# Attention block followed by a gated squared-ReLU MLP with layer norms

A Trainium2 kernel in Tile, and a series of changes to it. Each change is traced through the code, then its result is given.

The kernel first folds `expert_w` with `fc2_w`, then normalises blocks of 512 rows and computes q, k and v as matmuls over float32r high and low parts, three products per chunk through `Pass3`. The attention loop takes one query block per trip: `scores` fills score tiles and a running maximum, `softmax` exponentiates two key chunks per step and keeps a running row sum, `values` accumulates in PSUM, and `finish` reduces the sum with matmuls against `ones`. The last phase computes the MLP with seven block products in place of eight and adds the normalised result to the residual. Tiles come from tagged pools such as `"u"` with 14 slots. Tile derives every semaphore from the reads and writes of each tile, and `tc.manual_schedule()` wraps the last phase and all of the first but its last block.

## The inputs

The reference program's inputs, by name, type and shape:

~~~text
L0_attn_x: float32 [2, 2048, 1024]
L0_attn_Wqkv: float32 [1024, 768]
L0_attn_bqkv: float32 [768]
L0_attn_Wo: float32 [256, 1024]
L0_attn_bo: float32 [1024]
L0_ffn_gate_w: float32 [1024, 8]
L0_ffn_up_w: float32 [1024, 2048]
L0_ffn_down_w: float32 [2048, 1024]
L0_ffn_fc1_w: float32 [1024, 512]
L0_ffn_fc2_w: float32 [512, 1024]
L0_ffn_expert_w: float32 [512, 512]
L0_ffn_ln_gamma: float32 [1024]
L0_ffn_ln_beta: float32 [1024]
~~~

## The kernel

This version passes the check below.

~~~python
from contextlib import ExitStack
import concourse.bass as bass
import concourse.tile as tile
from concourse import mybir
from concourse.bass import ds, ts
from concourse.masks import make_identity
from concourse._compat import with_exitstack
FP = mybir.dt.float32
FR = mybir.dt.float32r
AF = mybir.ActivationFunctionType
ALU = mybir.AluOpType
AX = mybir.AxisListType
PSUM = bass.MemoryType.PSUM
DRAM = bass.MemoryType.DRAM
P = 128
SQ = 32
W = 512
U = 2048
LN_EPS = 1e-5
@with_exitstack
def kernel_body(
    ctx: ExitStack,
    tc: tile.TileContext,
    x: bass.AP,
    Wqkv: bass.AP,
    bqkv: bass.AP,
    Wo: bass.AP,
    bo: bass.AP,
    gate_w: bass.AP,
    up_w: bass.AP,
    down_w: bass.AP,
    fc1_w: bass.AP,
    fc2_w: bass.AP,
    expert_w: bass.AP,
    ln_gamma: bass.AP,
    ln_beta: bass.AP,
    out: bass.AP,
):
    nc = tc.nc
    B, S, C = x.shape
    D = C // 4
    INT = up_w.shape[1]
    LAT = fc1_w.shape[1]
    NE = gate_w.shape[1]
    NT = B * S
    NCC = C // P
    NDC = D // P
    NIC = INT // P
    NLC = LAT // P
    NKC = S // P
    NB = W // P
    NBLK = NT // W
    BPB = S // W
    SC = 1.0 / float(D) ** 0.5
    xf = x.flatten_outer_dims()
    of = out.flatten_outer_dims()
    const = ctx.enter_context(tc.tile_pool(name="const", bufs=1))
    small = ctx.enter_context(tc.tile_pool(name="small", bufs=3))
    up = ctx.enter_context(tc.tile_pool(name="unit", bufs=14))
    rp = ctx.enter_context(tc.tile_pool(name="row", bufs=9))
    hp = ctx.enter_context(tc.tile_pool(name="half", bufs=4))
    dram = ctx.enter_context(tc.tile_pool(name="dram", bufs=1, space=DRAM))
    psa = ctx.enter_context(tc.tile_pool(name="psa", bufs=4, space=PSUM))
    psb = ctx.enter_context(tc.tile_pool(name="psb", bufs=2, space=PSUM))
    psc = ctx.enter_context(tc.tile_pool(name="psc", bufs=2, space=PSUM))
    ex_guards = [tc.tile_pool(name=f"ex{a}", bufs=3) for a in "vk"]
    ex = {a: g.__enter__() for a, g in zip("vk", ex_guards)}
    def unit(name, dtype=FR):
        return up.tile([P, U], dtype, tag="u", name=name)
    def ex_unit(name, dtype=FR):
        return ex[name[0]].tile([P, U], dtype, tag="u", name=name)
    def row(name):
        return rp.tile([P, C], FP, tag="r", name=name)
    def half(name):
        return hp.tile([P, W], FP, tag="h", name=name)
    def bank(pool, name):
        return pool.tile([P, W], FP, tag="b", name=name)
    def f32(t):
        return t.bitcast(FP)
    ident = const.tile([P, P], FP, name="ident")
    make_identity(nc, ident)
    eps = const.tile([P, 1], FP, name="eps")
    nc.vector.memset(eps, LN_EPS)
    ones = const.tile([P, 1], FP, name="ones")
    nc.vector.memset(ones, 1.0)
    bqk_sb = const.tile([P, 2 * NDC], FP, name="bqk_sb")
    bv_sb = half("bv")[:, :D]
    gate = const.tile([P, NCC, 2 * NE], FR, name="gate")
    x1 = [dram.tile([W, C], FP, name=f"x1_{i}") for i in range(NBLK)]
    q_d = [dram.tile([P, C], FP, name=f"q_d{i}") for i in range(NBLK)]
    k_d = {i: dram.tile([P, U], FP, name=f"k_d{i}") for i in range(BPB, NBLK)}
    v_d = {i: dram.tile([P, U], FP, name=f"v_d{i}") for i in range(BPB, NBLK)}
    fc2e = dram.tile([LAT, C], FP, name="fc2e")
    class Pass3:
        def __init__(self, ps, n):
            self.ps, self.n, self.i, self.on = ps, 3 * n, 0, False
        def more(self):
            self.n, self.on = 2 * self.n, True
        def add(self, lhs, rhs):
            (lh, ll), (rh, rl) = lhs, rhs
            for a, b in ((lh, rh), (ll, rh), (lh, rl)):
                nc.tensor.matmul(
                    self.ps,
                    lhsT=a,
                    rhs=b,
                    start=self.i == 0,
                    stop=self.i == self.n - 1,
                    skip_group_check=self.on,
                )
                self.i += 1
    def split(t, hi, lo, eng=nc.vector):
        nc.scalar.copy(hi, t)
        eng.tensor_tensor(lo, t, f32(hi), ALU.subtract)
    late_ops = []
    def split_late(t, hi, lo):
        nc.scalar.copy(hi, t)
        late_ops.append(lambda: nc.vector.tensor_tensor(lo, t, f32(hi), ALU.subtract))
    def flush():
        for f in late_ops:
            f()
        late_ops.clear()
    def load(name, src):
        t = unit(name, FP)
        nc.sync.dma_start(out=t.rearrange("p (a b) -> p a b", b=src.shape[-1]), in_=src)
        return name, t
    def split_unit(name, t, eng=nc.vector):
        hi, lo = unit(name + "_h"), unit(name + "_l")
        split(t, hi, lo, eng)
        return hi, lo
    def cols(w, i, n):
        return w.rearrange("(c p) i -> p c i", p=P)[:, :, ts(i, n)]
    def ln_stats(parts, st=None):
        if st is None:
            st = small.tile([P, C // W, 6], FP, tag="st", name="st")
        for h, part in enumerate(parts):
            if part is not None:
                nc.vector.bn_stats(st[:, h, :], part)
        mv = small.tile([P, 2], FP, tag="mv", name="mv")
        nc.vector.bn_aggr(mv, st.rearrange("p a b -> p (a b)"))
        sd = small.tile([P, 1], FP, tag="sd", name="sd")
        nc.scalar.activation(sd, mv[:, 1:2], AF.Sqrt, bias=eps)
        return mv[:, 0:1], sd
    def inverse(sd):
        rs = small.tile([P, 1], FP, tag="rs", name="rs")
        nc.vector.reciprocal(rs, sd)
        return rs
    def load_row(src, q=nc.sync):
        r = row("xrow")
        q.dma_start(out=r, in_=src)
        return r
    def norm_row(r, q=nc.gpsimd):
        return norm_write(r, row_stats(r), q)
    def row_stats(r):
        return ln_stats([r[:, ts(h, W)] for h in range(C // W)])
    def normalise(r, stats):
        mean, sd = stats
        nc.vector.tensor_scalar(r, r, mean, inverse(sd), ALU.subtract, ALU.mult)
    def norm_write(r, stats, q=nc.gpsimd):
        normalise(r, stats)
        return transpose_write(r, q)
    def transpose_write(r, q=nc.gpsimd):
        b = row("xblk")
        nc.vector.transpose(
            b.rearrange("p (q k i) -> p q k i", q=P // SQ, i=SQ),
            r.rearrange("p (k i q) -> p q k i", k=NCC, i=SQ),
        )
        d = dram.tile([P, C], FP, tag="xt", name="xt_d", bufs=8)
        q.dma_start(out=d, in_=b)
        return d
    def fetch_tile(d, q=nc.gpsimd):
        xt = row("xt")
        q.dma_start(
            out=xt.rearrange("p (a f) -> p a f", a=P // SQ),
            in_=d.rearrange("(a i) (q f) -> (i q) a f", i=SQ, q=P // SQ),
        )
        return xt
    def split_tile(xt, t, xT):
        xv = xt.rearrange("p (a k j) -> p k a j", k=NCC, j=SQ)
        for g in range(NCC // 4):
            hi, lo = (
                v.rearrange("p (c n) -> p c n", n=W)[:, :, ts(t, P)].rearrange(
                    "p c (a j) -> p c a j", j=SQ
                )
                for v in xT[g]
            )
            split(xv[:, ts(g, 4)], hi, lo)
    def split_x(xts, half, t, X, split=split):
        xv = xts[t].rearrange("p (a k j) -> p k a j", k=NCC, j=SQ)[:, ts(half, NCC // 2)]
        hi, lo = (
            v.rearrange("p (c n) -> p c n", n=W)[:, :, ts(t, P)].rearrange(
                "p c (a j) -> p c a j", j=SQ
            )
            for v in X
        )
        split(xv, hi, lo)
    class Moments:
        def __init__(self, v, kind):
            self.v, self.kind = v, kind
            s1 = self.new("s1")
            self.nm = self.new("nm")
            nc.scalar.activation(self.junk(), v, AF.Identity, accum_out=s1)
            nc.scalar.mul(self.nm, s1, -1.0 / C)
        def new(self, a):
            return small.tile([P, 1], FP, tag=self.kind + a, name=a)
        def junk(self):
            return half("junk").bitcast(mybir.dt.bfloat16)
        def second(self):
            s2 = self.new("s2")
            self.sd = self.new("sd")
            nc.scalar.activation(self.junk(), self.v, AF.Square, bias=self.nm, accum_out=s2)
            nc.scalar.activation(self.sd, s2, AF.Sqrt, scale=1.0 / C, bias=eps)
        def inverse(self):
            rs = self.new("rs")
            nc.vector.reciprocal(rs, self.sd)
            return rs
        def normalise(self):
            rs, nb = self.inverse(), self.new("nb")
            nc.vector.tensor_tensor(nb, self.nm, rs, ALU.mult)
            nc.scalar.activation(self.v, self.v, AF.Identity, scale=rs, bias=nb)
    class Stats(Moments):
        def __init__(self, v):
            self.v, self.kind = v, "n"
            mean, self.sd = row_stats(v)
            self.nm = self.new("nm")
            nc.vector.tensor_scalar(self.nm, mean, -1.0, None, ALU.mult)
        def second(self):
            pass
    class NormBlock:
        def __init__(self, rows):
            self.rows, self.x, self.d, self.m = rows, [], [], []
        def step(self, t):
            rows, m = self.rows, self.m
            if t == 0:
                m += [Moments(rows[0], "n"), Stats(rows[1])]
                m[0].second()
                m[0].normalise()
                m.append(Moments(rows[2], "n"))
                m[2].second()
            if t + 1 < NB:
                m[t + 1].normalise()
            if t < NB:
                self.d.append(transpose_write(rows[t]))
                if t == 0:
                    m.append(Stats(rows[3]))
            if t:
                self.x.append(fetch_tile(self.d[t - 1]))
    def transpose_tile(r, t, xT):
        for g in range(NCC // 4):
            pt = bank(psc, "pt")
            for j in range(4):
                nc.tensor.transpose(pt[:, ts(j, P)], r[:, ts(4 * g + j, P)], ident)
            hi, lo = (v.rearrange("p (c n) -> p c n", n=W)[:, :, ts(t, P)] for v in xT[g])
            split(pt.rearrange("p (c n) -> p c n", n=P), hi, lo)
    def load_block(src, n, q=nc.sync):
        return [load_row(src[ds(n * W + t * P, P), :], q) for t in range(NB)]
    def new_xT(n):
        return [(unit(f"xh{n}_{g}"), unit(f"xl{n}_{g}")) for g in range(NCC // 4)]
    def x_chunk(xT, c, sl=slice(0, W)):
        return tuple(v.rearrange("p (c n) -> p c n", n=W)[:, c % 4, sl] for v in xT[c // 4])
    def piece(pr, c, n, sl):
        return tuple(v.rearrange("p (c n) -> p c n", n=n)[:, c, sl] for v in pr)
    NK = (NIC + NLC) // 2
    HU, HL, HC = INT // 2, LAT // 2, C // 2
    tsum = {}
    def as_piece(t, s):
        return t.rearrange("p (c n) -> p c n", n=P) if s == 0 else t
    def quarter(s, a, b):
        if s == 0:
            return [w[ts(a, HC), ts(b, n)] for w, n in ((up_w, HU), (fc1_w, HL))]
        return [w[ts(a, n), ts(b, HC)] for w, n in ((down_w, HU), (fc2e, HL))]
    def sum_tile(s, q):
        if (s, q) not in tsum:
            shapes = [(HC, n) if s == 0 else (n, HC) for n in (HU, HL)]
            tsum[s, q] = [
                dram.tile(list(sh), FP, name="wt_{}_{}_{}".format(len(tsum), s, i))
                for i, sh in enumerate(shapes)
            ]
        return tsum[s, q]
    FIRST = {1: (0, 1), 2: (1, 1), 3: (0, 1), 4: (1, 0)}
    SUMS = [(s, q) for s in range(2) for q in (1, 3, 2, 4)]
    COPIES = SUMS + [(s, q) for s in range(2) for q in ((0, 0), (1, 0), (1, 1))]
    ADDS = dict(zip((4, 5, 6, 8, 9, 10, 11, 13), SUMS))
    last = [None]
    def sum_step(i):
        s, q = COPIES[i]
        for o, t in zip(sum_tile(s, q), quarter(s, *FIRST.get(q, q))):
            nc.gpsimd.dma_start(out=o, in_=t)
        if i in ADDS:
            s, q = ADDS[i]
            if q % 2:
                terms = quarter(s, *((0, 0) if q == 1 else (1, 1)))
            else:
                terms = sum_tile(s, q // 2)
            for o, t in zip(sum_tile(s, q), terms):
                nc.gpsimd.dma_start(out=o, in_=t, accum_op=ALU.add, max_dma_last_dim=4096)
    kv = {}
    def hl(t):
        return t.rearrange("p (s n) -> p s n", s=2)
    def qkv_block(n, wqkv, xT, parts, after):
        keep = n < BPB
        units = {a: (unit if n == BPB - 1 else ex_unit)(f"{a}{n}") for a in "kv"}
        if keep:
            kv[n] = [units["k"], units["v"]]
        got = {}
        def v_tile(t):
            pm = bank(psa, "pv")
            if t % 2 == 0:
                got["v"] = half("v")
            acc = Pass3(pm[:, :D], NCC)
            for c in range(NCC):
                acc.add(x_chunk(xT, c, ts(t, P)), piece(wqkv[2], c, D, slice(0, D)))
            vt = got["v"][:, ts(t % 2, D)]
            nc.vector.tensor_tensor(vt, pm[:, :D], bv_sb, ALU.add)
            flush()
            split_late(vt, *(hl(units["v"])[:, s, ts(t, D)] for s in range(2)))
        def qk_chunk(a, dc):
            i = "qk".index(a)
            pm = bank(psa, "pq")
            acc = Pass3(pm, NCC)
            for c in range(NCC):
                acc.add(piece(wqkv[i], c, D, ts(dc, P)), x_chunk(xT, c))
            bias = bqk_sb[:, i * NDC + dc : i * NDC + dc + 1]
            flush()
            if a == "q":
                if dc == 0:
                    got["q"] = row("q")
                nc.scalar.activation(got["q"][:, ts(dc, W)], pm, AF.Identity, bias=bias)
            else:
                h, l = (hl(units[a])[:, s, ts(dc, W)] for s in range(2))
                nc.scalar.activation(h, pm, AF.Identity, bias=bias)
                nc.vector.scalar_tensor_tensor(l, pm, bias, f32(h), ALU.add, ALU.subtract)
        for j, (a, i) in enumerate(parts):
            v_tile(i) if a == "v" else qk_chunk(a, i)
            if (a, i) == ("q", NDC - 1):
                nc.gpsimd.dma_start(out=q_d[n], in_=got["q"])
            after(j)
        flush()
        if not keep:
            for a, d in (("k", k_d), ("v", v_d)):
                nc.gpsimd.dma_start(out=d[n], in_=f32(units[a]))
    order = list(range(BPB, NBLK)) + list(range(BPB))
    def begin(wqkv, xT):
        ew, f2_0 = (unit(a, FP) for a in ("ew", "f2_0"))
        ev = ew.rearrange("p (c n) -> p c n", n=LAT)
        for i in range(NLC):
            nc.sync.dma_start(out=ev[:, :, ts(i, P)], in_=cols(expert_w, i, P))
        for i in range(NLC):
            nc.sync.dma_start(out=f2_0[:, ts(i, W)], in_=fc2_w[ts(i, P), 0:W])
        f2 = [f2_0]
        first = load_block(xf, order[0])
        f2.append(load("f2_1", cols(fc2_w, 1, W))[1])
        ws = {i: load(f"w{i}", cols(Wqkv, i, D)) for i in (2, 0)}
        rows = load_block(xf, order[1])
        ws[1] = load("w1", cols(Wqkv, 1, D))
        nc.gpsimd.dma_start(out=bqk_sb, in_=bqkv[0 : 2 * D].rearrange("(f p) -> p f", p=P))
        nc.gpsimd.dma_start(out=bv_sb, in_=bqkv[2 * D : 3 * D].partition_broadcast(P))
        eh, el = unit("eh"), unit("el")
        for mc in range(NLC):
            pt = bank(psc, "pt")
            for lc in range(NLC):
                nc.tensor.transpose(pt[:, ts(lc, P)], ew[:, ds(lc * LAT + mc * P, P)], ident)
            split(pt, eh[:, ts(mc, LAT)], el[:, ts(mc, LAT)])
        def split_f2(h, eng):
            f2h, f2l = unit(f"f2h{h}"), unit(f"f2l{h}")
            for mc in range(NLC):
                split(f2[h][:, ts(mc, W)], f2h[:, ts(mc, W)], f2l[:, ts(mc, W)], eng)
            return f2h, f2l
        def fold(f2hl, first=None):
            accs = [Pass3(bank(psa, "pf"), NLC) for _ in range(NLC)]
            for mc in range(NLC):
                if first:
                    first(mc)
                for lc in range(NLC):
                    accs[lc].add(
                        piece((eh, el), mc, LAT, ts(lc, P)), piece(f2hl, mc, W, slice(0, W))
                    )
            return accs
        def folded(h, accs):
            r = unit(f"fold{h}", FP)
            for lc in range(NLC):
                nc.scalar.copy(r[:, ts(lc, W)], accs[lc].ps)
            return r
        accs = fold(split_f2(0, nc.vector))
        stats = [row_stats(first[0])]
        for t in range(NB):
            if t + 1 < NB:
                stats.append(row_stats(first[t + 1]))
            normalise(first[t], stats[t])
            if t == 0:
                f2hl = split_f2(1, nc.gpsimd)
            elif t == 2:
                wqkv[2] = split_unit(*ws[2], nc.gpsimd)
        r = [folded(0, accs)]
        r.append(folded(1, fold(f2hl, lambda t: transpose_tile(first[t], t, xT))))
        wqkv[0] = split_unit(*ws[0])
        wqkv[1] = split_unit(*ws[1], nc.gpsimd)
        return NormBlock(rows), r
    def split_q(n, r):
        t = unit(f"q{n}")
        split(r, *(hl(t)[:, s, :] for s in range(2)))
        return t
    def load_kv(name, src, alloc):
        t = alloc(name)
        nc.sync.dma_start(out=f32(t), in_=src)
        return t
    st = {}
    def kv_home(j):
        return ex_unit if j < 2 * BPB - 1 else unit
    def kv_chunk(n, i, k):
        return kv[(n // BPB) * BPB + k // 4][i]
    def start(n, r):
        st[n] = {"s": [], "p": [], "q": split_q(n, r)}
    def scores(n, k):
        s = st[n]
        if k % 4 == 0:
            s["s"].append(unit(f"s{n}_{k // 4}", FP))
        pm = bank(psb, "ps")
        acc = Pass3(pm, NDC)
        kk, q = hl(kv_chunk(n, 0, k)), hl(s["q"])
        for dc in range(NDC):
            acc.add(
                tuple(kk[:, i, ds(dc * W + (k % 4) * P, P)] for i in range(2)),
                tuple(q[:, i, ts(dc, W)] for i in range(2)),
            )
        nc.scalar.copy(s["s"][k // 4][:, ts(k % 4, W)], pm)
        if k == 0:
            s["max"] = half(f"max{n}")
            nc.scalar.copy(s["max"], pm)
        else:
            nc.vector.tensor_tensor(s["max"], pm, s["max"], ALU.max)
    def row_max(n):
        s = st[n]
        pt = bank(psc, "pmx")
        for t in range(NB):
            nc.tensor.transpose(pt[:, ts(t, P)], s["max"][:, ts(t, P)], ident)
        m4 = small.tile([P, NB], FP, tag="m4", name="m4")
        nc.vector.tensor_reduce(m4, pt.rearrange("p (t k) -> p t k", k=P), AX.X, ALU.max)
        s["mb"] = bank(psc, "pmb")
        for t in range(NB):
            nc.tensor.transpose(
                s["mb"][:, ts(t, P)], m4[:, t : t + 1].to_broadcast([P, P]), ident
            )
    def softmax(n, j):
        s = st[n]
        s["p"].append(unit(f"p{n}_{j}"))
        e = s["s"][j // 2][:, ts(j % 2, C)]
        hi, lo = (hl(s["p"][j])[:, i, :] for i in range(2))
        e2 = e.rearrange("p (k n) -> p k n", n=W)
        mb = s["mb"].unsqueeze(1).to_broadcast([P, 2, W])
        nc.vector.tensor_tensor(e2, e2, mb, ALU.subtract)
        nc.scalar.activation(e, e, AF.Exp, scale=SC)
        split(e, hi, lo)
        if j == 0:
            s["e0"] = e
        elif j == 1:
            s["sum"] = row(f"sum{n}")
            nc.vector.tensor_tensor(s["sum"], s["e0"], e, ALU.add)
        else:
            nc.vector.tensor_tensor(s["sum"], s["sum"], e, ALU.add)
    def values(n, k):
        s = st[n]
        if k == 0:
            s["o"] = [Pass3(bank(psa, "po"), NKC) for _ in range(NDC)]
        v = hl(kv_chunk(n, 1, k))
        for dc in range(NDC):
            s["o"][dc].add(
                tuple(v[:, i, ds((k % 4) * D + dc * P, P)] for i in range(2)),
                tuple(hl(s["p"][k // 2])[:, i, ts(k % 2, W)] for i in range(2)),
            )
    def finish(n):
        s = st[n]
        o = s["oT"] = unit(f"o{n}")
        h, l = (hl(o)[:, i, :] for i in range(2))
        for dc in range(NDC):
            pm = s["o"][dc].ps
            nc.scalar.copy(h[:, ts(dc, W)], pm)
            nc.vector.tensor_tensor(l[:, ts(dc, W)], pm, f32(h)[:, ts(dc, W)], ALU.subtract)
        pt = bank(psc, "psum")
        for t in range(NB):
            for i in range(2):
                nc.tensor.matmul(
                    pt[:, t : t + 1],
                    lhsT=s["sum"][:, ds(i * W + t * P, P)],
                    rhs=ones,
                    start=i == 0,
                    stop=i == 1,
                )
        s["ri"] = small.tile([P, NB], FP, tag="ri", name="ri")
        nc.vector.reciprocal(s["ri"], pt[:, :NB])
    def project(n):
        s = st.pop(n)
        o = hl(s["oT"])
        for t in range(NB):
            r = row("xres")
            nc.sync.dma_start(out=r, in_=xf[ds(n * W + t * P, P), :])
            last[0] = nc.gpsimd.dma_start(
                out=r, in_=bo.partition_broadcast(P), accum_op=ALU.add
            )
            for h in range(C // W):
                pm = bank(psa if n + 1 < NBLK else psc, "pw")
                acc = Pass3(pm, NDC)
                for dc in range(NDC):
                    acc.add(
                        tuple(o[:, i, ds(dc * W + t * P, P)] for i in range(2)),
                        piece(wo, dc, C, ts(h, W)),
                    )
                nc.vector.scalar_tensor_tensor(
                    r[:, ts(h, W)], pm, s["ri"][:, t : t + 1], r[:, ts(h, W)], ALU.mult, ALU.add
                )
            nc.sync.dma_start(out=x1[n][ts(t, P), :], in_=r)
    V = [("v", t) for t in range(NB)]
    QK = [(a, dc) for a in "qk" for dc in range(NDC)]
    def a_block(i, norm, xT, x3):
        nxt = []
        after_next = []
        def after(j):
            if i + 1 == NBLK:
                if j == 0:
                    x3()
                elif j == 2 * NB - 1:
                    start(0, load_row(q_d[0]))
                    for k in range(NKC):
                        scores(0, k)
                    start(1, load_row(q_d[1]))
                    row_max(0)
                return
            if j == 0:
                x3()
            if j < NB:
                norm.step(j)
            if j == NB - 1:
                norm.step(NB)
                if i + 2 < NBLK:
                    after_next.append(NormBlock(load_block(xf, order[i + 2], nc.gpsimd)))
                nxt.append(new_xT(f"a{i}"))
            elif j > NB:
                split_tile(norm.x[j - NB - 1], j - NB - 1, nxt[0])
        qkv_block(order[i], wqkv, xT, V + QK, after)
        if nxt:
            return (after_next or [None])[0], nxt[0], lambda: split_tile(norm.x[3], 3, nxt[0])
    wqkv, xT = {}, new_xT("a")
    with tc.manual_schedule():
        norm, fold = begin(wqkv, xT)
        x3 = lambda: None
        steps = list(range(len(COPIES)))
        for i in range(NBLK - 1):
            norm, xT, x3 = a_block(i, norm, xT, x3)
            if i == 0:
                for h in range(C // W):
                    nc.gpsimd.dma_start(
                        out=cols(fc2e, h, W), in_=fold[h].rearrange("p (c n) -> p c n", n=W)
                    )
            if i >= NBLK // 2:
                sum_step(steps.pop(0))
    a_block(NBLK - 1, None, xT, x3)
    wo_f = [load_row(Wo[ts(dc, P), :]) for dc in range(NDC)]
    g_f = half("g_f")[:, : NCC * NE].rearrange("p (c e) -> p c e", c=NCC)
    nc.gpsimd.dma_start(out=g_f, in_=gate_w.rearrange("(c p) e -> p c e", p=P))
    LAG = 3
    xts = []
    for n in range(1, NBLK + 1):
        if n == NBLK:
            X = {p: (unit("xh"), unit("xl")) for p in ("p1", "p2")}
        lag = LAG if n > 1 else LAG + 2
        for k in range(NKC + lag):
            if n + 1 < NBLK:
                if k == 0:
                    q_row = load_row(q_d[n + 1])
                elif k == NKC // 2:
                    start(n + 1, q_row)
            if n < NBLK and k < NKC:
                scores(n, k)
            if k >= lag:
                values(n - 1, k - lag)
                if n == BPB and (k - LAG) % 4 == 3:
                    j = BPB + (k - LAG) // 4
                    kv[j].append(load_kv(f"v{j}", v_d[j], kv_home(j)))
            if n == 1 and k == 1:
                softmax(0, 0)
            if n == 1 and k % 2 and 1 < k < NKC:
                softmax(0, k // 2)
            elif n > 1 and k % 2 == 0 and k + 2 < NKC:
                softmax(n - 1, k // 2 + 1)
            if k == NKC // 2 and n in range(2, 2 + NB):
                xts.append(load_row(x1[0][ts(n - 2, P), :]))
            elif k == 5 and n in range(3, 3 + NB):
                xts[n - 3] = norm_row(xts[n - 3], nc.sync)
            elif n == NBLK:
                if k < NB:
                    xts[k] = fetch_tile(xts[k], nc.sync)
                elif k % 2 == 0 and k >= 6 and k < 6 + 2 * NB:
                    split_x(xts, 0, k // 2 - 3, X["p1"])
            if k in (2, 8) and n > 1 and steps:
                with tc.issue_after(last[0].ins):
                    sum_step(steps.pop(0))
            if n == 1 and k == NKC // 2:
                wo = unit("wo_h"), unit("wo_l")
                for dc in range(NDC):
                    split(wo_f[dc], *(v[:, ts(dc, C)] for v in wo))
                split(g_f, gate[:, :, 0:NE], gate[:, :, NE : 2 * NE])
            if k == NKC - 1:
                if n == BPB - 1:
                    for j in range(BPB, 2 * BPB):
                        kv[j] = [load_kv(f"k{j}", k_d[j], kv_home(j))]
                if n < NBLK:
                    row_max(n)
        finish(n - 1)
        if n < NBLK:
            softmax(n, 0)
        project(n - 1)
    for g in reversed(ex_guards):
        g.__exit__(None, None, None)
    gp = ctx.enter_context(tc.tile_pool(name="gp", bufs=1))
    spp = ctx.enter_context(tc.tile_pool(name="spp", bufs=4))
    wv = ctx.enter_context(tc.tile_pool(name="wv", bufs=1))
    wk = ctx.enter_context(tc.tile_pool(name="wk", bufs=6))
    gamma_sb = gp.tile([P, C], FP, name="gamma")
    RIGHT = {"p1": (0, 0), "p2": (1, 0), "p3": (1, 1), "p4": 4, "p5": 1, "p6": 2, "p7": 3}
    def up_order(lag):
        order = [("p1", i) for i in range(lag)]
        for i in range(NK):
            order += ([("p1", i + lag)] if i + lag < NK else []) + [("p2", i)]
        return order + [(p, i) for p in ("p4", "p6", "p5", "p3", "p7") for i in range(NK)]
    UPS = [up_order(4 if b == 0 else 1) for b in range(NBLK // 2)]
    DOWN = [(p, i) for p in ("p1", "p2", "p6", "p5", "p3", "p7", "p4") for i in range(NK)]
    NBB = NBLK // 2
    pieces = [(b, s, *w) for b in range(NBB) for s in range(2) for w in (UPS[b], DOWN)[s]]
    kept, staged, cast, ready = {}, [], [], []
    LATE = 5
    def source(s, q, i):
        t, j = (tsum[s, q][0], i) if i < HU // P else (tsum[s, q][1], i - HU // P)
        return t[:, ts(j, P)].rearrange("(c p) i -> p c i", p=P) if s == 0 else t[ts(j, P), :]
    def stage():
        b, s, p, i = pieces.pop(0)
        if len(pieces) < LATE and early:
            staged.append((early.pop(0), False, None))
            return
        n_w[0] += 1
        w = (wk if n_w[0] % 7 else wv).tile([P, 2 * W], FR, tag="w", name="w")
        if (s, p, i) in kept:
            nc.sync.dma_start(out=w.bitcast(FP), in_=kept[s, p, i])
            staged.append((w, False, None))
            return
        nc.sync.dma_start(out=as_piece(f32(w)[:, W : 2 * W], s), in_=source(s, RIGHT[p], i))
        staged.append((w, True, (s, p, i) if b == 1 or i % 2 == 0 else None))
    early, n_w = [], [0]
    def load_early(i):
        w = rp.tile([P, 2 * W], FR, tag="r", name="w")
        b, *key = pieces[i - LATE]
        nc.sync.dma_start(out=w.bitcast(FP), in_=kept[tuple(key)])
        early.append(w)
    def cast_piece():
        w, raw, key = staged.pop(0)
        if raw:
            nc.scalar.copy(w[:, 0:W], f32(w)[:, W : 2 * W])
        cast.append((w, raw, key))
    def end_piece():
        w, raw, key = cast.pop(0)
        if raw:
            v = f32(w)
            nc.vector.tensor_tensor(w[:, W : 2 * W], v[:, W : 2 * W], v[:, 0:W], ALU.subtract)
        if key:
            kept[key] = dram.tile([P, 2 * W], FP, name="w_{}_{}_{}".format(*key))
            nc.gpsimd.dma_start(out=kept[key], in_=w.bitcast(FP))
        ready.append((w[:, 0:W], w[:, W : 2 * W]))
    def next_piece():
        while (pieces or staged or cast) and len(ready) < 3:
            if cast:
                end_piece()
            while pieces and len(staged) < 2:
                stage()
            if staged and not cast:
                cast_piece()
        return ready.pop(0)
    n_bank = [0]
    def acc_bank(name):
        n_bank[0] += 1
        return bank(psb if n_bank[0] % 3 == 2 else psa, name)
    def x_view(xt, half):
        return xt.rearrange("p (a h f) -> p h a f", a=P // SQ, h=2)[:, half]
    add = nc.vector.tensor_tensor
    def sums_x(x_t, t):
        a11, a12 = (x_view(x_t[0][t], h) for h in range(2))
        a21, a22 = (x_view(x_t[1][t], h) for h in range(2))
        add(a22, a21, a22, ALU.subtract)
        add(a21, a11, a21, ALU.subtract)
        add(a11, a11, a22, ALU.subtract)
        add(a12, a12, a11, ALU.subtract)
    PLACE = {
        "p1": (0, 0), "p2": (0, 1), "p4": (1, 1), "p6": (0, 0), "p5": (1, 1), "p3": (0, 1),
        "p7": (1, 0),
    }
    def gate_part(X, half):
        pg = bank(psc, "pg")
        for i in range(2):
            for c in range(4):
                m = NE if i else 2 * NE
                nc.tensor.matmul(
                    pg[:m, :],
                    lhsT=gate[:, half * 4 + c, 0:m],
                    rhs=piece(X, c, W, slice(0, W))[i],
                    start=(i == 0 and c == 0),
                    stop=(i == 1 and c == 3),
                )
        return pg[: 2 * NE, :]
    class Gate:
        def __init__(self, gs):
            self.gs = gs
        def largest(self):
            pt = bank(psc, "pgt")
            for t in range(NB):
                nc.tensor.transpose(
                    pt[:, ts(t, 2 * NE)], self.gs[:, ts(t, P)], ident[: 2 * NE, : 2 * NE]
                )
            lg = small.tile([P, NB, NE], FP, tag="lg", name="lg")
            nc.vector.tensor_reduce(
                lg,
                pt[:, : 2 * NB * NE].rearrange("p (t j e) -> p t e j", t=NB, e=NE),
                AX.X,
                ALU.add,
            )
            m8 = small.tile([P, NB, 8], FP, tag="m8", name="m8")
            for t in range(NB):
                nc.vector.max(m8[:, t, :], lg[:, t, :])
            self.rw = small.tile([P, NB], FP, tag="rw", name="rw")
            nc.vector.tensor_tensor(self.rw, m8[:, :, 0], m8[:, :, 1], ALU.add)
        def spread(self):
            pb = bank(psc, "pgb")
            for t in range(NB):
                rw = self.rw[:, t : t + 1].to_broadcast([P, P])
                nc.tensor.transpose(pb[:, ts(t, P)], rw, ident)
            rwb = half("rwb")
            nc.scalar.copy(rwb, pb)
            return rwb
    class Norm:
        STEPS = NB + 7
        def __init__(self, n):
            self.n, self.i, self.half = n, 0, 0
            self.r, self.m, self.d, self.x = {}, {}, {}, {}
        def step(self, halves=(0, 1)):
            load, first, second, norm, write, fetch = (
                self.i - lag for lag in (0, 2, 3, 4, 5, 7)
            )
            if 0 in halves:
                if load in range(NB):
                    self.r[load] = load_row(x1[self.n][ts(load, P), :])
                if write in range(NB):
                    self.d[write] = transpose_write(self.r[write])
                if norm in range(NB):
                    self.m[norm].normalise()
            if 1 in halves:
                if second in range(NB):
                    self.m[second].second()
                if first in range(NB):
                    self.m[first] = Moments(self.r[first], "n")
                if fetch in range(NB):
                    self.x[fetch] = fetch_tile(self.d[fetch])
                self.i += 1
        def half_step(self):
            if self.i < Norm.STEPS:
                self.step((self.half,))
                self.half = 1 - self.half
    class Out:
        def __init__(self, n, t, y, res=None):
            self.n, self.t, self.y, self.res = n, t, y, res
            if res is None:
                if t % 2 == 0:
                    res_pair[:] = [unit("res", FP)]
                self.res = res_pair[0][:, ts(t % 2, C)]
            nc.sync.dma_start(out=self.res, in_=x1[n][ts(t, P), :])
        def add_beta(self):
            nc.gpsimd.dma_start(
                out=self.res, in_=ln_beta.partition_broadcast(P), accum_op=ALU.add
            )
        def first(self):
            self.m = Moments(self.y, "o")
        def second(self):
            self.m.second()
        def write(self):
            y, rs = self.y, self.m.inverse()
            stt = nc.vector.scalar_tensor_tensor
            stt(y, y, self.m.nm, gamma_sb, ALU.add, ALU.mult)
            stt(y, y, rs, self.res, ALU.mult, ALU.add)
            nc.gpsimd.dma_start(out=of[ds(self.n * W + self.t * P, P), :], in_=y)
    res_pair, todo, loaded, first, second = [], [], [], [], []
    def out_step():
        if second:
            second.pop(0).write()
        if first:
            second.append(first.pop(0))
            second[-1].second()
        if loaded:
            first.append(loaded.pop(0))
            first[-1].add_beta()
            first[-1].first()
        if todo:
            loaded.append(Out(*todo.pop(0)))
    def new_x():
        return unit("xh"), unit("xl")
    def relu(o, v):
        nc.scalar.activation(o, v, AF.Relu)
    def square(v):
        nc.scalar.activation(v, v, AF.Square)
    t1 = xts
    with tc.manual_schedule():
        for b in range(NBB):
            if b == 0:
                norm2 = Norm(1)
            x_t = [t1, None]
            h = {}
            def h_at(name, i, n=1):
                if i < HU // P:
                    key, q = (name, i // 4), i % 4
                else:
                    key, q = (name in ("11", "12"), "l"), i - HU // P
                    q += 2 * (name in ("12", "21"))
                if key not in h:
                    h[key] = unit(f"h{b}", FP)
                return h[key][:, ds((q + 1 - n) * W, n * W)]
            FROM = {
                "p1": "11", "p2": "12", "p6": None, "p5": "21", "p3": "12", "p7": "11", "p4": "22",
            }
            todo_s = DOWN[:]
            sp_sum, sp_cast, sp = [], [], []
            def sum_s():
                p, k = todo_s.pop(0)
                a11, a12, a21, a22 = (h_at(a, k) for a in ("11", "12", "21", "22"))
                if p == "p6":
                    v = half("s2")
                    add(v, a11, a22, ALU.add)
                else:
                    v = h_at(FROM[p], k)
                if p == "p5":
                    add(a21, a21, a22, ALU.subtract)
                elif p == "p2":
                    add(a11, a11, a21, ALU.subtract)
                sp_sum.append((v, a12 if p == "p6" else None))
            def cast_s(t=None):
                v, a12 = sp_sum.pop(0)
                if t is None:
                    t = spp.tile([P, 2 * W], FR, tag="sp", name="sp")
                nc.scalar.copy(t[:, 0:W], v)
                sp_cast.append((v, t, a12))
            def end_s():
                v, t, a12 = sp_cast.pop(0)
                add(t[:, W : 2 * W], v, f32(t)[:, 0:W], ALU.subtract)
                if a12 is not None:
                    add(a12, a12, v, ALU.subtract)
                sp.append(t)
            def step_s(at=None):
                if sp_cast:
                    end_s()
                if sp_sum:
                    cast_s(at)
                if todo_s:
                    sum_s()
            def more_s(n):
                while (todo_s or sp_sum or sp_cast) and len(sp) < n:
                    step_s()
            def next_s():
                more_s(2)
                return sp.pop(0)
            if b == 0:
                nc.gpsimd.dma_start(out=gamma_sb, in_=ln_gamma.partition_broadcast(P))
            rwb, acc = [None, None], {}
            n_bank[0] = 1
            for m, (p, i) in enumerate(UPS[b]):
                flush()
                w = next_piece()
                if p != "p2":
                    acc[i] = Pass3(acc_bank("pu"), NCC // 2)
                ps = acc[i].ps
                if p == "p2":
                    acc[i].more()
                for c in range(NCC // 2):
                    acc[i].add(piece(w, c, P, slice(0, P)), piece(X[p], c, W, slice(0, W)))
                lat, pair = i >= HU // P, i % 2 and i < HU // P
                c22, c21 = h_at("22", i), h_at("21", i) if m >= 2 * NK else None
                if p == "p1":
                    nc.scalar.copy(c22, ps)
                elif p == "p2":
                    if lat:
                        add(h_at("11", i), ps, rwb[0], ALU.mult)
                    else:
                        relu(h_at("11", i), ps)
                        if pair:
                            square(h_at("11", i, 2))
                elif p == "p4":
                    nc.scalar.copy(c21, ps)
                elif p == "p6":
                    add(c22, ps, c22, ALU.subtract)
                    add(c21, c21, c22, ALU.subtract)
                elif p == "p5":
                    add(c22, c22, ps, ALU.add)
                elif p == "p3":
                    c12 = h_at("12", i)
                    add(c12, c22, ps, ALU.add)
                    if lat:
                        add(c12, c12, rwb[0], ALU.mult)
                    elif pair:
                        relu(h_at("12", i, 2), h_at("12", i, 2))
                        square(h_at("12", i, 2))
                else:
                    add(c21, c21, ps, ALU.add)
                    add(c22, c22, ps, ALU.subtract)
                    if lat:
                        add(c21, c21, rwb[1], ALU.mult)
                        add(c22, c22, rwb[1], ALU.mult)
                    elif pair:
                        for v in ("21", "22"):
                            relu(h_at(v, i, 2), h_at(v, i, 2))
                            square(h_at(v, i, 2))
                if m % 2 and m < 15:
                    out_step()
                if b == 0 and m in (0, 1, 2, 4, 6, 8, 9, 10, 11, 12, 13):
                    norm2.step()
                if b == 0 and m < NB:
                    split_x(x_t[0], 1, m, X["p2"], split_late)
                m4 = 12 if b == 0 else 10
                if m == m4:
                    x_t[1] = norm2.x
                    X["p4"] = new_x()
                if m > m4 and (m - m4) % 2 and (m - m4) // 2 < NB:
                    split_x(x_t[1], 1, (m - m4) // 2, X["p4"], split_late)
                elif m >= 2 * NK and p != "p7":
                    n = {"p4": "p6", "p6": "p5", "p5": "p3", "p3": "p7"}[p]
                    if i == 1:
                        X[n] = new_x()
                    if i % 2 and i < 2 * NB:
                        if p == "p4":
                            sums_x(x_t, i // 2)
                        r_, f_ = PLACE[n]
                        split_x(x_t[r_], f_, i // 2, X[n], split_late)
                if (p, i) == ("p1", 0 if b else 4):
                    ga = half("ga")[: 2 * NE, :]
                    nc.scalar.copy(ga, gate_part(X["p1"], 0))
                elif (p, i) == ("p2", 0):
                    gs = half("gs")[: 2 * NE, :]
                    add(gs, ga, gate_part(X["p2"], 1), ALU.add)
                    gt = Gate(gs)
                elif (p, i) == ("p4", 1):
                    add(ga, ga, gate_part(X["p4"], 1), ALU.add)
                elif (p, i) == ("p7", 0):
                    add(ga, ga, gate_part(X["p7"], 0), ALU.subtract)
                    gt = Gate(ga)
                if m == 6 or (p, i) == ("p7", 3):
                    gt.largest()
                elif m == 10 or (p, i) == ("p7", 6):
                    rwb[p == "p7"] = gt.spread()
                if p == "p7" and i >= NK - 5:
                    step_s()
            X = {}
            y = [unit(f"y{b}_{i}", FP) for i in range(4)]
            def y_at(r, c, t):
                return y[2 * r + t // 2][:, ds((t % 2) * C + c * W, W)]
            def ended(r):
                for t in range(NB):
                    todo.append((2 * b + r, t, y[2 * r + t // 2][:, ts(t % 2, C)]))
            more = b + 1 < NBB
            if more:
                norm1, norm2 = Norm(2 * b + 2), Norm(2 * b + 3)
            for j, p in enumerate(("p1", "p2", "p6", "p5", "p3", "p7", "p4")):
                if p in ("p1", "p6", "p5", "p7"):
                    pools = (psb, psb, psc, psc) if p in ("p1", "p5") else (psa,) * 4
                    accs = [Pass3(bank(q, "pd"), NK) for q in pools]
                else:
                    for a in accs:
                        a.more()
                late = LATE if not more and p == "p4" else 0
                def down(t, s, w):
                    accs[t].add(tuple(s[:, ds(i * W + t * P, P)] for i in range(2)), w)
                for k in range(NK - late):
                    flush()
                    w, s = next_piece(), next_s()
                    for t in range(NB):
                        down(t, s, w)
                    if more:
                        if j < 6 and k < NK - 2:
                            (norm1, norm2)[j // 3].half_step()
                        if j >= 5 and k % 2 and k < 2 * NB:
                            n = "p1" if j == 5 else "p2"
                            if k == 1:
                                X[n] = new_x()
                            split_x(norm1.x, j - 5, k // 2, X[n], split_late)
                    if not more and j == 2 and k == 0:
                        ended(1)
                        tiles = todo[-NB:]
                        del todo[-NB:]
                    elif not more and j == 3 and k % 2 == 0 and k < 2 * NB:
                        tiles[k // 2] = Out(*tiles[k // 2], row("res"))
                    elif not more and j == 4 and k % 2 == 0 and k < 2 * LATE:
                        load_early(k // 2)
                        if k < 2 * NB:
                            tiles[k // 2].add_beta()
                    if j == 5 and k % 2 == 0 or j == 6 and k in (0, 2):
                        out_step()
                if late:
                    last_w = [next_piece() for _ in range(late)]
                    both = unit("last")
                    while len(sp) < late:
                        i = len(sp) + len(sp_cast) - late + 2
                        step_s(both[:, ts(i, 2 * W)] if sp_sum and i >= 0 else None)
                    last = [(sp.pop(0), w) for w in last_w]
                for t in range(NB):
                    for s, w in last if late else ():
                        down(t, s, w)
                    ps, u, v = accs[t].ps, y_at(1, 0, t), y_at(1, 1, t)
                    if p == "p1":
                        nc.scalar.copy(u, ps)
                    elif p == "p2":
                        nc.scalar.copy(y_at(0, 0, t), ps)
                    elif p == "p6":
                        add(u, ps, u, ALU.subtract)
                    elif p == "p5":
                        add(v, u, ps, ALU.add)
                    elif p == "p3":
                        add(y_at(0, 1, t), u, ps, ALU.add)
                    elif p == "p7":
                        add(v, v, ps, ALU.subtract)
                    else:
                        add(u, ps, u, ALU.subtract)
                    if late:
                        tiles[t].first()
                        tiles[t].second()
                        if t:
                            tiles[t - 1].write()
                if late:
                    tiles[-1].write()
                if p == "p3":
                    ended(0)
                elif p == "p4" and not late:
                    ended(1)
            if more:
                t1 = norm1.x
        while todo or loaded or first or second:
            out_step()
_INS = [
    "L0_attn_x",
    "L0_attn_Wqkv",
    "L0_attn_bqkv",
    "L0_attn_Wo",
    "L0_attn_bo",
    "L0_ffn_gate_w",
    "L0_ffn_up_w",
    "L0_ffn_down_w",
    "L0_ffn_fc1_w",
    "L0_ffn_fc2_w",
    "L0_ffn_expert_w",
    "L0_ffn_ln_gamma",
    "L0_ffn_ln_beta",
]
def kernel(**inputs):
    import numpy as _np
    import concourse.bacc as _bacc
    import concourse.tile as _tile
    from concourse import mybir as _mybir
    from concourse.bass_utils import run_bass_kernel_spmd as _run
    nc = _bacc.Bacc("TRN2", target_bir_lowering=False, num_devices=1)
    arrays, args = {}, []
    for name in _INS:
        a = _np.ascontiguousarray(inputs[name])
        arrays[f"in_{name}_dram"] = a
        args.append(
            nc.dram_tensor(
                f"in_{name}_dram", a.shape, _mybir.dt.from_np(a.dtype), kind="ExternalInput"
            ).ap()
        )
    shape = tuple(inputs["L0_attn_x"].shape)
    args.append(nc.dram_tensor("out_0_dram", shape, FP, kind="ExternalOutput").ap())
    with _tile.TileContext(nc) as tc:
        kernel_body(tc, *args)
    r = _run(nc, [arrays], core_ids=[0])
    return r.results[0]["out_0_dram"]
~~~

## The check

Each version is built for the chip and then run in the instruction-level simulator with its race detector on. The run must end, and the outputs must be finite and agree with the reference within bounds. A version can fail by a data race (a PSUM bank conflict among them), a semaphore race, a deadlock, NaN or inf, wrong values, a read of memory that it has not written, or a refusal by the build. The simulator fills memory that was never written with NaN and refuses most reads of bytes that still belong to an earlier tile. Tile gives a tile its slot at its first write; tiles of one tag take their slots in the order in which the code first writes them, while other ready work may be reordered; a deadlock over slots is found when the kernel is built.

## Change 1, to the kernel above

~~~diff
--- before.py
+++ after.py
@@ -306,11 +306,22 @@
             pm = bank(psa, "pv")
             if t % 2 == 0:
                 got["v"] = half("v")
-            acc = Pass3(pm[:, :D], NCC)
             for c in range(NCC):
-                acc.add(x_chunk(xT, c, ts(t, P)), piece(wqkv[2], c, D, slice(0, D)))
+                xh, xl = x_chunk(xT, c, ts(t, P))
+                w = wqkv[2][c // 4].rearrange("p (c n) -> p c n", n=2 * D)[:, c % 4]
+                ops = [(pm, xh, w), (pm[:, :D], xl, w[:, :D])]
+                for i, (o, x_, w_) in enumerate(ops[:: 1 if c + 1 < NCC else -1]):
+                    nc.tensor.matmul(
+                        o,
+                        lhsT=x_,
+                        rhs=w_,
+                        start=c + i == 0,
+                        stop=c == NCC - 1 and i == 1,
+                        skip_group_check=True,
+                    )
             vt = got["v"][:, ts(t % 2, D)]
             nc.vector.tensor_tensor(vt, pm[:, :D], bv_sb, ALU.add)
+            nc.vector.tensor_tensor(vt, pm[:, D : 2 * D], vt, ALU.add)
             flush()
             split_late(vt, *(hl(units["v"])[:, s, ts(t, D)] for s in range(2)))
         def qk_chunk(a, dc):
@@ -389,7 +400,11 @@
             if t == 0:
                 f2hl = split_f2(1, nc.gpsimd)
             elif t == 2:
-                wqkv[2] = split_unit(*ws[2], nc.gpsimd)
+                wqkv[2] = [unit(f"w2_{i}") for i in range(2)]
+                for i, u in enumerate(wqkv[2]):
+                    wv = ws[2][1].rearrange("p (c n) -> p c n", n=D)[:, ts(i, NCC // 2)]
+                    uv = u.rearrange("p (c n) -> p c n", n=2 * D)
+                    split(wv, uv[:, :, 0:D], uv[:, :, D : 2 * D], nc.gpsimd)
         r = [folded(0, accs)]
         r.append(folded(1, fold(f2hl, lambda t: transpose_tile(first[t], t, xT))))
         wqkv[0] = split_unit(*ws[0])
@@ -447,6 +462,10 @@
         hi, lo = (hl(s["p"][j])[:, i, :] for i in range(2))
         e2 = e.rearrange("p (k n) -> p k n", n=W)
         mb = s["mb"].unsqueeze(1).to_broadcast([P, 2, W])
+        last = j == NKC // 2 - 1
+        if last:
+            half_sum = s["sum"][:, 0:W]
+            nc.vector.tensor_tensor(half_sum, half_sum, s["sum"][:, W:C], ALU.add)
         nc.vector.tensor_tensor(e2, e2, mb, ALU.subtract)
         nc.scalar.activation(e, e, AF.Exp, scale=SC)
         split(e, hi, lo)
@@ -455,8 +474,11 @@
         elif j == 1:
             s["sum"] = row(f"sum{n}")
             nc.vector.tensor_tensor(s["sum"], s["e0"], e, ALU.add)
+        elif not last:
+            nc.vector.tensor_tensor(s["sum"], s["sum"], e, ALU.add)
         else:
-            nc.vector.tensor_tensor(s["sum"], s["sum"], e, ALU.add)
+            for i in range(2):
+                nc.vector.tensor_tensor(half_sum, half_sum, e[:, ts(i, W)], ALU.add)
     def values(n, k):
         s = st[n]
         if k == 0:
@@ -477,14 +499,9 @@
             nc.vector.tensor_tensor(l[:, ts(dc, W)], pm, f32(h)[:, ts(dc, W)], ALU.subtract)
         pt = bank(psc, "psum")
         for t in range(NB):
-            for i in range(2):
-                nc.tensor.matmul(
-                    pt[:, t : t + 1],
-                    lhsT=s["sum"][:, ds(i * W + t * P, P)],
-                    rhs=ones,
-                    start=i == 0,
-                    stop=i == 1,
-                )
+            nc.tensor.matmul(
+                pt[:, t : t + 1], lhsT=s["sum"][:, ts(t, P)], rhs=ones, start=True, stop=True
+            )
         s["ri"] = small.tile([P, NB], FP, tag="ri", name="ri")
         nc.vector.reciprocal(s["ri"], pt[:, :NB])
     def project(n):
~~~

The change packs high and low `wqkv[2]` halves side by side so `v_tile` issues two matmuls per chunk, and folds the softmax row sum to `W` columns before `finish`. Two things are to be checked: whether the `pm` accumulation, under its `start`/`stop` flags, sums all three products over every chunk, and whether the first `W` columns of `s["sum"]` count every exponential once when `finish` reads them.

`load` spreads NCC chunks of D columns over U = 2048, so C is 1024, NCC is 8 and D is 256. Each new unit holds four chunks of 512 columns, high then low. `(pm, xh, w)` puts xh·wh in columns 0-255 and xh·wl in 256-511; `(pm[:, :D], xl, w[:, :D])` adds xl·wh to the first half. `start=c + i == 0` holds only for the first 512-column matmul, which sets the whole bank; the other 15 add, as the Trainium skill's PSUM page describes. At c = 7 the reversed list puts the 512-column matmul last, with `stop`. Two `tensor_tensor` lines add both halves and the bias into `vt` before `split_late` reads it.

Steps before the last leave even key chunks in columns 0-511 of `s["sum"]` and odd ones in 512-1023. The last step adds the right half into `half_sum`, then both halves of its own `e`. These are tracked accesses of one tile, so they run in order, and `finish` follows. Its four reads `ts(t, P)` cover exactly those 512 columns, so every exponential counts once.

Verdict: it passes the check.

Result: the version passed the check.

## Change 2, to the kernel above

~~~diff
--- before.py
+++ after.py
@@ -447,6 +447,10 @@
         hi, lo = (hl(s["p"][j])[:, i, :] for i in range(2))
         e2 = e.rearrange("p (k n) -> p k n", n=W)
         mb = s["mb"].unsqueeze(1).to_broadcast([P, 2, W])
+        last = j == NKC // 2 - 1
+        if last:
+            half_sum = s["sum"][:, 0:W]
+            nc.vector.tensor_tensor(half_sum, half_sum, s["sum"][:, W:C], ALU.add)
         nc.vector.tensor_tensor(e2, e2, mb, ALU.subtract)
         nc.scalar.activation(e, e, AF.Exp, scale=SC)
         split(e, hi, lo)
~~~

The change makes the last `softmax` step add the second half of `s["sum"]` into its first half before the step's exponentials are added. Two things are to be checked: whether the in-place `half_sum` add is ordered after the previous step's add into `s["sum"]`, and whether the columns of `s["sum"]` that `finish` reduces together count every exponential exactly once.

The step before the last writes `s["sum"]` with `nc.vector.tensor_tensor(s["sum"], s["sum"], e, ALU.add)`. The new add reads and writes the same row tile, and the steps are called in rising j, so Tile's dependency on that tile orders the new add behind the earlier one. This place holds.

At that moment columns 0 to W-1 hold the even key chunks of all earlier steps and columns W to C-1 hold the odd ones. The new line adds the odd sums into the left half, and nothing clears the right half. The unchanged `else` branch then adds the last `e` at full width. `finish` still runs `for i in range(2)` with `lhsT=s["sum"][:, ds(i * W + t * P, P)]`, so it adds left and right.

The odd chunks of steps 0 to NKC//2 - 2 therefore enter twice: the sum counts NKC//2 - 1 chunks too many. `s["ri"]` is the reciprocal of this inflated sum, and `project` multiplies every attention row by it, so the outputs are wrong.

Verdict: it gives wrong values.

Result: the version gave wrong values.

~~~text
output 0 (2, 2048, 1024): relative error 2.166e-02 (under 2e-2 is asked for); farthest at (1, 114, 927): -2.3697879314422607 for -0.37052708864212036
~~~

## Change 3, to the kernel above

~~~diff
--- before.py
+++ after.py
@@ -389,7 +389,11 @@
             if t == 0:
                 f2hl = split_f2(1, nc.gpsimd)
             elif t == 2:
-                wqkv[2] = split_unit(*ws[2], nc.gpsimd)
+                wqkv[2] = [unit(f"w2_{i}") for i in range(2)]
+                for i, u in enumerate(wqkv[2]):
+                    wv = ws[2][1].rearrange("p (c n) -> p c n", n=D)[:, ts(i, NCC // 2)]
+                    uv = u.rearrange("p (c n) -> p c n", n=2 * D)
+                    split(wv, uv[:, :, 0:D], uv[:, :, D : 2 * D], nc.gpsimd)
         r = [folded(0, accs)]
         r.append(folded(1, fold(f2hl, lambda t: transpose_tile(first[t], t, xT))))
         wqkv[0] = split_unit(*ws[0])
~~~

The change stores the split value weights in two units `w2_0` and `w2_1`, each holding half of the chunks with high and low parts side by side. Two things are to be checked: whether the slices `v_tile` takes from `wqkv[2]` through `piece` are the high and low parts of chunk `c`, and whether the two units obtain their slots in an order the `"u"` tag can serve.

`load` fills one unit of U = 2048 columns with NCC chunks of D, so NCC is 8 and D is 256. In blocks of 256 columns the diff writes `w2_0` as h0, l0, h1, l1, h2, l2, h3, l3 and `w2_1` as h4, l4, up to h7, l7. `v_tile` still calls `piece(wqkv[2], c, D, slice(0, D))`, which takes block c of the first unit as the high part and block c of the second as the low part.

For c = 0 that gives h0 and h4, where h0 and l0 belong. For c = 1 it gives l0 and l4; for c = 2, h1 and h5. `Pass3.add` multiplies these with x chunk c, so every x chunk meets weights of other chunks, and full-size high parts enter as corrections.

The slots are in order: `ew`, `f2_0`, `f2_1`, three `w` units, `eh`, `el` and four `f2` splits make 12, and `w2_0` then `w2_1` make 14, the count of the `"u"` tag. The build succeeds, but every v tile is wrong, and the attention output with it.

Verdict: it gives wrong values.

Result: the version gave wrong values.

~~~text
output 0 (2, 2048, 1024): relative error 6.941e-02 (under 2e-2 is asked for); farthest at (0, 498, 588): -4.1773362159729 for 3.0099081993103027
~~~

## Change 4, on top of change 1

~~~diff
--- before.py
+++ after.py
@@ -462,10 +462,6 @@
         hi, lo = (hl(s["p"][j])[:, i, :] for i in range(2))
         e2 = e.rearrange("p (k n) -> p k n", n=W)
         mb = s["mb"].unsqueeze(1).to_broadcast([P, 2, W])
-        last = j == NKC // 2 - 1
-        if last:
-            half_sum = s["sum"][:, 0:W]
-            nc.vector.tensor_tensor(half_sum, half_sum, s["sum"][:, W:C], ALU.add)
         nc.vector.tensor_tensor(e2, e2, mb, ALU.subtract)
         nc.scalar.activation(e, e, AF.Exp, scale=SC)
         split(e, hi, lo)
@@ -474,11 +470,8 @@
         elif j == 1:
             s["sum"] = row(f"sum{n}")
             nc.vector.tensor_tensor(s["sum"], s["e0"], e, ALU.add)
-        elif not last:
+        else:
             nc.vector.tensor_tensor(s["sum"], s["sum"], e, ALU.add)
-        else:
-            for i in range(2):
-                nc.vector.tensor_tensor(half_sum, half_sum, e[:, ts(i, W)], ALU.add)
     def values(n, k):
         s = st[n]
         if k == 0:
@@ -499,9 +492,14 @@
             nc.vector.tensor_tensor(l[:, ts(dc, W)], pm, f32(h)[:, ts(dc, W)], ALU.subtract)
         pt = bank(psc, "psum")
         for t in range(NB):
-            nc.tensor.matmul(
-                pt[:, t : t + 1], lhsT=s["sum"][:, ts(t, P)], rhs=ones, start=True, stop=True
-            )
+            for i in range(2):
+                nc.tensor.matmul(
+                    pt[:, t : t + 1],
+                    lhsT=s["sum"][:, ds(i * W + t * P, P)],
+                    rhs=ones,
+                    start=i == 0,
+                    stop=i == 1,
+                )
         s["ri"] = small.tile([P, NB], FP, tag="ri", name="ri")
         nc.vector.reciprocal(s["ri"], pt[:, :NB])
     def project(n):
~~~

The change removes the `half_sum` fold, so `softmax` adds full-width exponentials at every step and `finish` sums both halves of `s["sum"]` with paired matmuls. Two things are to be checked: whether the pairs' `start` and `stop` flags keep each column of `pt` intact while the columns share a bank, and whether `softmax` and `finish` together count every exponential exactly once.

`pt` is one bank from `psc`, and column t receives two matmuls in a row: i = 0 with `start`, i = 1 with `stop`. The Trainium skill's PSUM page says `first_mm` clears the bank's written-bits, not its data. The start for column t + 1 is issued after column t already has both halves, and TensorE completes matmuls in program order; Tile also serialises accesses of two engines to one bank of a tile. Within a pair no other start touches the bank, so i = 1 finds the bit set and adds. The finished columns keep their data until `nc.vector.reciprocal(s["ri"], pt[:, :NB])`.

In `softmax`, j = 0 saves `s["e0"]`, j = 1 writes `s["e0"] + e`, and every later j up to NKC//2 - 1 adds its `e` over all C columns. Step j covers key chunks 2j and 2j + 1, left and right. With the fold gone, neither half holds anything of the other. `finish` reads offsets `i * W + t * P`, t from 0 to 3 and i from 0 to 1, which cover the 1024 columns once each, so each exponential counts once.

Verdict: it passes the check.

Result: the version passed the check.
